# A change to a kernel

A Trainium2 kernel in raw Bass. Each change is traced through the code before it is run; then its result is given, and at the end why.

## The inputs

From the reference program:

~~~python
kernel_name = 'mk_lm_tower_d1_tok_ids256_r4_e03eda'
~~~

The reference program's inputs, by name, type and shape:

~~~text
x: int32 [4, 512]
mask_BSS_b0_1: bool [4, 512, 512]
fside_BSS_rel_dist: float32 [4, 512, 512]
L0_tok_atom_embed: float32 [100, 64]
L0_tok_neighbor_embed: float32 [100, 64]
L0_tok_w_rd: float32 [64]
L0_tok_w1: float32 [128, 64]
L0_tok_b1: float32 [64]
L0_tok_gamma: float32 [64]
L0_tok_beta: float32 [64]
L0_tok_w2: float32 [64, 64]
L0_tok_b2: float32 [64]
L0_attn_pos_phases: float32 [4096, 32]
L0_attn_window_deltas: float32 [5]
L0_attn_mc_w: float32 [64, 64]
L0_attn_mc_b: float32 [64]
L0_attn_hop_w1: float32 [96, 64]
L0_attn_hop_b1: float32 [64]
L0_attn_hop_w2: float32 [64, 132]
L0_attn_hop_b2: float32 [132]
L0_attn_cpe_w: float32 [64, 32]
L0_attn_cpe_b: float32 [32]
L0_attn_ve_w: float32 [64, 64]
L0_attn_ve_b: float32 [64]
L0_attn_kce_w: float32 [64, 64]
L0_attn_kce_b: float32 [64]
L0_attn_ksk_w1: float32 [128, 64]
L0_attn_ksk_b1: float32 [64]
L0_attn_ksk_w2: float32 [64, 32]
L0_attn_ksk_b2: float32 [32]
L0_attn_sg_w1: float32 [64, 32]
L0_attn_sg_b1: float32 [32]
L0_attn_sg_w2: float32 [32, 1]
L0_attn_sg_b2: float32 [1]
L0_attn_ln_g: float32 [64]
L0_attn_ln_b: float32 [64]
L0_attn_out_w: float32 [64, 64]
L0_attn_out_b: float32 [64]
L0_ffn_Wg: float32 [64, 8]
L0_ffn_bg: float32 [8]
L0_ffn_W1: float32 [8, 64, 128]
L0_ffn_b1: float32 [8, 128]
L0_ffn_W2: float32 [8, 128, 64]
L0_ffn_b2: float32 [8, 64]
~~~

## The kernel

This version passes the check below. Parts that the changes do not touch are left out, as marked.

~~~python
from contextlib import ExitStack
import numpy as np
import concourse.bass as bass
from concourse import mybir
F32 = mybir.dt.float32
F32R = mybir.dt.float32r
BF16 = mybir.dt.bfloat16
U8 = mybir.dt.uint8
I8 = mybir.dt.int8
I32 = mybir.dt.int32
ALU = mybir.AluOpType
ACT = mybir.ActivationFunctionType
AX_X = mybir.AxisListType.X
P = 128
B, L, D = 4, 512, 64
NG, NH_ = 2, 2
NC = L // P
ATOMS = 100
PH, H, W = 32, 4, 5
E, HID = 8, 128
SGH = 32
EPS = 1e-5
BIG = 2.0 ** 100
PI = float(np.float32(np.pi))
TWO_PI = 6.283185
C1 = 6.28125
C2 = float(2 * np.pi - 6.28125)
ROUND = 1.5 * 2.0 ** 23
RS_BITS, RS_A, RS_B, RS_C, RS_D = 1595601536.0, -2.42901563461125, 1.2658638376298397, 1.3383844523617254, 1.1492265884538582
MASK_ROWS = 32
BIAS_AT, MASK_AT = D, D + MASK_ROWS
HB = 6
VK = 2 * (2 * D + PH)
EARLY = [("atom_T1", D + 1, ATOMS), ("neigh_T", D, ATOMS), ("w1a_b1", D + 1, D), ("w1b", D, D),
         ("w_rd", D, 1), ("part_id", P, 1), ("pick", B, B)]
FOLD = [("ident", P, P), ("gamma", P, 1), ("beta", P, 1), ("w2_bd", P, P), ("b2_rows", P, D), ("tri", P, P),
# ... lines 37 to 39 left out
LATE = [("pp_T", PH, L), ("hop1x_bd", P, P), ("hop1p", PH, P), ("hop_b1", P, 1), ("ksk1x_bd", P, P),
# ... lines 41 to 43 left out
FFN = [("wg_bd", P, 2 * E), ("bg", P, E), ("e_w1", P, E * HID), ("e_w2", P, E * D), ("e_b2", P, D),
       ("tie", P, E)]
ORDER = ("T0 T0 T0 T0 T1 T1 T0 T0 T1 T0 T1 P0 P0 T1 P0 T1 Q0 P0 T1 W0 P0 Q0 P1 Q0 P1 Q0 Q0 Q0 P1 C0 Q0 Q0 P1 C0 "
# ... lines 47 to 49 left out
def follow(stages):
    running = {}
    for name in ORDER:
        if name not in running:
            running[name] = stages[name[0]](int(name[1]))
        next(running[name])
def offsets(table):
    at, out = 0, {}
    for name, rows, cols in table:
        out[name] = (rows, at, at + cols)
        at += cols
    return out, at
def tower(nc, ids, dist, mask, early, folded, late, ffn, mrows, out):
    early_at, early_n = offsets(EARLY)
# ... lines 64 to 66 left out
    with ExitStack() as ctx:
        def sb(name, shape, dt=F32):
            return ctx.enter_context(nc.sbuf_tensor(name, shape, dt))
        def sem(name):
            return ctx.enter_context(nc.semaphore(name))
        bank = [ctx.enter_context(nc.psum_tensor(f"bank{i}", [P, 512], F32)) for i in range(8)]
# ... lines 73 to 76 left out
        def view(tile, table):
            return {k: tile[0:r, a:b] for k, (r, a, b) in table.items()}
        K = view(early_sb, early_at) | view(late_sb, late_at) | view(ffn_sb, ffn_at) | view(fold_sb, fold_at)
# ... lines 80 to 84 left out
        PM = P + NH_
# ... lines 86 to 101 left out
        NA = NC * PH + W
# ... lines 103 to 143 left out
        wtmp = sb("wtmp", [P, 32, W])
        wden = sb("wden", [P, 32])
        csum = sb("csum", [P, 2, 32])
        wscr = sb("wscr", [P, 5, 32])
        gcr = sb("gcr", [P, NG, 8])
        phi = sb("phi", [P, 32])
        mag = sb("mag", [P, 32])
        thn = sb("thn", [P, 8, H * PH])
        thn_flat = thn[:, :, :].rearrange("p t q -> p (t q)")
# ... lines 153 to 158 left out
        dist_flat = dist_sb[:, :, :, :].rearrange("p b c l -> p (b c l)")
        q_t = dist_flat[:, 0:1024].rearrange("p (c f i) -> p c f i", f=NH_, i=P)
        k_t = dist_flat[:, 1024:2048].rearrange("p (c f i) -> p c f i", f=NH_, i=P)
        s_m = dist_flat[:, 2048:3072].rearrange("p (a k f i) -> p a k f i", a=2, k=2, i=P)
        state = dist_flat[:, 3072:3072 + 3 * P].rearrange("p (c d) -> p c d", d=P)
        comb = dist_flat[:, 3584:4096].rearrange("p (c f d) -> p c f d", f=NH_, d=D)
# ... lines 165 to 187 left out
        names = """spin_set pos_set ones_set w1_centred w2_centred out_centred tables_mm tables_set ids_set spread_mm onehot_set neigh_mm neigh_set diag_off
# ... lines 189 to 191 left out
            center_mm center_set center_tanh st_mm st_set kq_tanh st_tanh gate_set gate_mm gate_read
            w_pre w_exp at_arg at_set kph_abs_set k_feat th_sum th_even th_set tha_set sin_set cos_set q_sum phi_set mag_set q_cos q_sin
            ktr_mm ktr_set qtr_mm qtr_set s_mm s_masked state_mm state_set out_mm comb_sq var_mm var_read values_set th_base gcr_set stored_q
            cct_set attn_mm h3_set tok_mean_set hx_set
            x2_sq x2_scaled x2_hi first_best x2t_mm x2t_set xhl_set xp1_mm xp1_set score_mm score_read mask_set xp2_mm xp2_set w1_hi w1_lo
            hid_mm hid_set y_base b2_hi b2_lo y_mm y_copied yt_mm y_set""".split()
        S = {n: sem(n) for n in names}
# ... lines 199 to 204 left out
        def v8(t):
            return t.rearrange("p c f d -> p (c f) d")
        def bc(t, n):
            return t.unsqueeze(2).broadcast_to([P, t.shape[1], n])
        def bc_rows(t, n):
            return t.unsqueeze(2).broadcast_to([t.shape[0], t.shape[1], n])
        def rows_bc(t, n):
            return t.unsqueeze(1).broadcast_to([P, n, t.shape[1]])
        def b3(i):
            return bank[i][:, :].rearrange("p (t d) -> p t d", d=D)
        def with_mean(n):
            return bank[5 + 2 * n][:, 0:2 * PM].rearrange("p (c d) -> p c d", d=PM)
        def rows_of(n):
            return with_mean(n)[:, :, 0:P].rearrange("p c (f d) -> p c f d", d=D)
        def means_of(n):
            return with_mean(n)[:, :, P:PM]
        def pair(t, c):
            return t[:, c, :, :].rearrange("p f d -> p (f d)")
        def hid_rows(at):
            return bank[first_bank[at] if at < 3 else hid_bank[at % 3]][:, :]
        def flat(t):
            return t.rearrange("p a b -> p (a b)")
        def values(g):
            return vk[:, g, :, 2 * D:4 * D].rearrange("p c (f d) -> p c f d", d=D)
        @block.sync
        def _(sp):
            sp.dma_start(ids_sb, ids).then_inc(ids_in, 16)
            sp.dma_start(early_sb[:, :], early).then_inc(early_in, 16)
            def load_pair(g):
                at = slice(2 * g * (NC * L // 4), (2 * g + 2) * (NC * L // 4))
                sp.dma_start(mask_in[:, 2 * g:2 * g + 2], mask[:, at].rearrange("p (b c l) -> p b c l", b=2, c=NC)).then_inc(masks_in[g], 16)
                for b in (2 * g, 2 * g + 1):
                    sp.dma_start(dist_sb[:, b], dist[b].rearrange("p (c j) -> p c j", c=NC)).then_inc(dist_in[b], 16)
# ... lines 238 to 291 left out
            def project(g):
                if g:
                    yield
                yield
                yield
                yield
                yield
                yield
            def queries(g):
                for _ in range(8):
                    yield
            def chunks(g):
                for _ in range(9):
                    yield
            def weights(g):
                yield
            def experts(g):
                for _ in range(25):
                    yield
            follow({"T": token, "P": project, "Q": queries, "C": chunks, "W": weights, "X": experts})
        @block.scalar
        def _(act):
# ... lines 314 to 393 left out
            def queries(g):
                act.wait_ge(S["w_pre"], g + 1)
                nc.scalar.activation(wexp[:], wexp[:], ACT.Exp).then_inc(S["w_exp"], 1)
                yield
                def magnitudes():
                    act.wait_ge(S["kq_tanh"], g + 1)
                    act.wait_ge(S["st_tanh"], g + 1)
                    if g:
                        act.wait_ge(S["k_feat"], 2 * g)
                    nc.scalar.activation(kph_abs[:], kph[:, g], ACT.Abs).then_inc(S["kph_abs_set"], 1)
                if g == 0:
                    magnitudes()
                yield
                if g:
                    magnitudes()
                act.wait_ge(S["kph_abs_set"], g + 1)
                for k in range(2):
# ... lines 411 to 420 left out
                act.wait_ge(S["at_arg"], g + 1)
                nc.scalar.activation(wscr[:, 3], wscr[:, 2], ACT.Arctan).then_inc(S["at_set"], 1)
                if g:
                    for t in range(2, 8):
# ... lines 425 to 449 left out
            def chunks(g):
                for k in range(2):
                    act.wait_ge(S["ktr_mm"], 2 * g + k + 1)
                    if g:
                        act.wait_ge(S["out_mm"], NC * g)
                    nc.scalar.copy(k_t[:, 2 * k:2 * k + 2].rearrange("p c f i -> p (c f i)"),
                                   bank[4 + k][:, :]).then_inc(S["ktr_set"], 1)
                yield
                for k in range(2):
                    act.wait_ge(S["qtr_mm"], 2 * g + k + 1)
                    nc.scalar.copy(q_t[:, 2 * k:2 * k + 2].rearrange("p c f i -> p (c f i)"),
                                   bank[6 + k][:, :]).then_inc(S["qtr_set"], 1)
                yield
                yield
                yield
                yield
                yield
                act.wait_ge(S["out_mm"], NC * (g + 1))
                if g:
                    act.wait_ge(S["var_mm"], g)
                    act.wait_ge(S["attn_mm"], 2 * g)
                nc.scalar.activation(sq_c[:, :], bank[7][:, :], ACT.Square, scale=D ** -0.5).then_inc(S["comb_sq"], 1)
                nc.scalar.copy(cc_t[:, :], bank[7][:, :]).then_inc(S["cct_set"], 1)
                yield
                yield
                act.wait_ge(S["h3_set"], g + 1)
                nc.scalar.activation(sq[:, :, 0:D], v8(h3[:, g]), ACT.Square, scale=D ** -0.5).then_inc(S["x2_sq"], 1)
                yield
            def weights(g):
                act.wait_ge(ffn_in, 32)
                nc.scalar.copy(eb2[picked, 0:D], K["e_b2"][picked, :]).then_inc(S["b2_hi"], 1)
                nc.scalar.copy(w1lo[:, :], rest_in).then_inc(S["w1_hi"], 1)
                nc.scalar.copy(w1hi[:, :], K["e_w1"]).then_inc(S["w1_hi"], 1)
                yield
            def experts(g):
# ... lines 485 to 503 left out
                def copy_y(k):
                    act.wait_ge(S["y_mm"], 8 * g + 4 * k + 4)
                    if g:
                        act.wait_ge(S["yt_mm"], k + 1)
                    if g and k:
                        for n in range(2):
                            nc.scalar.copy(y_t[:, k, 2 * P * n:2 * P * (n + 1)], bank[2][:, 2 * P * n:2 * P * (n + 1)]).then_inc(S["y_copied"], 1)
                    else:
                        nc.scalar.copy(y_t[:, k], bank[2][:, :]).then_inc(S["y_copied"], 1)
                for n in range(19):
                    if n == 10:
                        copy_y(0)
                    if n < 16:
                        at = 16 * g + n
                        act.wait_ge(S["hid_mm"], at + 1)
                        if at >= HB:
                            act.wait_ge(S["y_mm"], (at - HB) // 2 + 1)
                        nc.scalar.activation(hid[:, at % HB], hid_rows(at), ACT.Gelu).then_inc(S["hid_set"], 1)
                    if n == 18 and g == 0:
                        copy_y(1)
# ... lines 524 to 529 left out
        def _(pe):
            ident = K["ident"]
            def spin_products(n, i):
                for _ in range(n):
                    nc.tensor.matmul(bank[i][:, :], spin[:, 0:P], spin[:, :], start=True, stop=True)
            def fold():
                pe.wait_ge(fold_in, 16)
                nc.tensor.matmul(bank[3][:, 0:P], K["kce_T_bd"], K["ksk1c_bd"], start=True, stop=True)
                nc.tensor.matmul(bank[3][:, P:P + 1], K["ksk1c_dup"], K["kce_b"], start=True, stop=True)
                nc.tensor.matmul(bank[3][:, P + 64:P + 64 + D], K["ln_b"], K["out_w"], start=True,
                                 stop=True).then_inc(S["fold_mm"], 1)
            def token(g):
                if g == 0:
                    def spread(n):
                        nc.tensor.matmul(bank[n][0:ATOMS, :], pick_bf[:, n * ATOMS:(n + 1) * ATOMS], ids_bf[:, :],
                                         start=True, stop=True).then_inc(S["spread_mm"], 1)
# ... lines 546 to 561 left out
                for t in range(8):
                    at = (8 * g + t) * P
                    mm = nc.tensor.matmul(b3(5 if g == 0 else 7)[:, t], onehot[:, at:at + P], tables[:, D:2 * D],
                                          start=True, stop=True)
                mm.then_inc(S["neigh_mm"], 1)
# ... lines 567 to 570 left out
                def rows(f):
                    return bank[4][f * D:(f + 1) * D, :]
# ... lines 573 to 620 left out
            def project(g):
# ... lines 622 to 634 left out
                def joint(c, i):
                    if g:
                        nc.tensor.matmul(bank[i][:, 0:VK], ident[:, 0:1].broadcast_to([P, P]), K["vk_b"], start=True, stop=False)
                        pe.wait_ge(S["xt_set"], 2)
                    nc.tensor.matmul(bank[i][:, 0:VK], x_t[:, c * P:(c + 1) * P], K["vk_bd"], start=(g == 0),
                                     stop=True).then_inc(S["vk_mm"], 1)
                def hop_and_gate():
                    pe.wait_ge(S["xt_set"], g + 1)
                    nc.tensor.matmul(bank[1][:, :], K["hop1x_bd"], x_t[:, :], start=False, stop=True).then_inc(S["hop_mm"], 1)
                    if g:
                        pe.wait_ge(S["center_set"], 2 * g)
                    nc.tensor.matmul(bank[2][0:2 * SGH, :], K["sg1_bd"], x_t[:, :], start=True,
                                     stop=True).then_inc(S["sg_mm"], 1)
                def storage():
                    i = ksk_bank[g]
                    nc.tensor.matmul(bank[i][:, :], K["ksk1x_bd"], x_t[:, :], start=True, stop=False)
                    pe.wait_ge(S["cx_set"], g + 1)
                    nc.tensor.matmul(bank[i][:, :], wk_bd[:, :], cx[:, :], start=False, stop=True).then_inc(S["ksk_mm"], 1)
                def last_joints():
                    for c, i in ((2, 3), (3, 0)):
                        pe.wait_ge(S["vk_set"], NC * g + c - 1)
                        joint(c, i)
# ... lines 657 to 694 left out
                def center(k, i):
                    for c in (0, 1):
                        mm = nc.tensor.matmul(bank[i][:, c * 256:(c + 1) * 256],
                                              hop_g[:, (2 * k + c) * P:(2 * k + c + 1) * P], K["hop2c_bd"],
                                              start=True, stop=True)
                    mm.then_inc(S["center_mm"], 1)
# ... lines 701 to 711 left out
                pe.wait_ge(S["gate_set"], g + 1)
                nc.tensor.matmul(bank[0][:, 0:8], K["tri"], gate[:, g], start=True, stop=True)
                for n in range(1, NC):
                    mm = nc.tensor.matmul(bank[0][:, 2 * n:8], ones[:, 0:P], gate[:, g, 0:8 - 2 * n], start=False,
# ... lines 716 to 718 left out
            def queries(g):
                for _ in range(8):
                    yield
            def chunks(g):
# ... lines 723 to 734 left out
                        mm = nc.tensor.transpose(bank[4 + k][:, t * P:(t + 1) * P], feat[:, g, 1, 4 * k + t], ident)
                    mm.then_inc(S["ktr_mm"], 1)
                yield
                if g == 0:
                    pe.wait_ge(S["ksk_set"], NG)
                    pe.wait_ge(S["q_cos"], 2)
                    spin_products(2, 7)
                pe.wait_ge(S["q_sum"], 2 * g + 2)
                pe.wait_ge(S["stored_q"], g + 1)
                if g:
                    pe.wait_ge(S["state_set"], 3 * g)
                    pe.wait_ge(S["tok_mean_set"], g)
                else:
                    pe.wait_ge(S["h1_norm"], NG)
                    pe.wait_ge(S["h_mean_set"], NG)
                for k in range(2):
                    for t in range(4):
                        mm = nc.tensor.transpose(bank[6 + k][:, t * P:(t + 1) * P], feat[:, g, 0, 4 * k + t], ident)
                    mm.then_inc(S["qtr_mm"], 1)
                yield
                def scores(c):
                    at = g * NC + c
                    pe.wait_ge(S["qtr_set"], 2 * g + c // 2 + 1)
                    pe.wait_ge(S["ktr_set"], 2 * g + 2)
                    if g:
                        pe.wait_ge(S["hid_set"], 2)
                    if c:
                        pe.wait_ge(S["s_masked"], 2 * at - 1)
                    lo, hi = slice(0, D), slice(D, P)
                    nc.tensor.matmul(bank[4][:, 0:2 * P], k_t[lo, c, 0], q_t[lo, c].rearrange("p f i -> p (f i)"),
                                     start=True, stop=True).then_inc(S["s_mm"], 1)
                    if c:
                        pe.wait_ge(S["s_masked"], 2 * at)
                    for f in range(NH_):
                        mm = nc.tensor.matmul(bank[5][:, f * P:(f + 1) * P], k_t[hi, c, f], q_t[hi, c, f], start=True, stop=True)
                    mm.then_inc(S["s_mm"], 1)
                def chunk_state(c):
                    pe.wait_ge(S["state_set"], 3 * g + c) if c else pe.wait_ge(S["qtr_set"], 2 * g + 1)
                    if c == 0:
                        pe.wait_ge(S["values_set"], g + 1)
                    nc.tensor.matmul(bank[6][0:D, 0:P], feat[:, g, 1, 2 * c, 0:D], vk[:, g, c, 0:P], start=True, stop=True)
                    for f in range(NH_):
                        mm = nc.tensor.matmul(bank[6][D:P, f * D:(f + 1) * D], feat[:, g, 1, 2 * c + f, D:P],
                                              values(g)[:, c, f], start=True, stop=True)
                    mm.then_inc(S["state_mm"], 1)
                def out_rows(c, f):
                    return bank[7][f * D:(f + 1) * D, c * P:(c + 1) * P]
                def outputs(c):
                    if c == 0:
                        pe.wait_ge(S["qtr_set"], 2 * g + 2)
                    if g == 0 and c == 3:
                        pe.wait_ge(S["center_set"], 2 * NG)
                        spin_products(1, 2)
                    pe.wait_ge(S["s_masked"], 2 * (g * NC + c + 1))
                    if c:
                        pe.wait_ge(S["state_set"], 3 * g + c)
                    for f in range(NH_):
                        nc.tensor.matmul(out_rows(c, f), vk[:, g, c, f * D:(f + 1) * D], s_m[:, c % 2, 0, f],
                                         start=True, stop=False, skip_group_check=True)
                    for f in range(NH_):
                        mm = nc.tensor.matmul(out_rows(c, f), values(g)[:, c, f], s_m[:, c % 2, 1, f],
                                              start=False, stop=(c == 0), skip_group_check=True)
                    if c:
                        for f in range(NH_):
                            mm = nc.tensor.matmul(out_rows(c, f), state[:, c - 1, f * D:(f + 1) * D], q_t[:, c, f],
                                                  start=False, stop=True, skip_group_check=True)
                    mm.then_inc(S["out_mm"], 1)
                scores(0)
                yield
                for c in range(NC):
                    if c + 1 < NC:
                        scores(c + 1)
                        chunk_state(c)
                    outputs(c)
                    if c < NC - 1:
                        yield
                yield
                if g == 0:
                    spin_products(3, 2)
                pe.wait_ge(S["comb_sq"], g + 1)
                for c in range(NC):
                    mm = nc.tensor.matmul(bank[4][:, c * NH_:(c + 1) * NH_], sq_c[:, c * P:(c + 1) * P], K["half_ones"],
                                          start=True, stop=True)
                mm.then_inc(S["var_mm"], 1)
                pe.wait_ge(S["cct_set"], g + 1)
                pe.wait_ge(S["out_centred"], 2)
                for c in range(NC):
                    mm = nc.tensor.matmul(with_mean(c // 2)[:, c % 2], cc_t[:, c * P:(c + 1) * P], outw_ext[:, :],
                                          start=True, stop=True)
                    if c % 2:
                        mm.then_inc(S["attn_mm"], 1)
                yield
                yield
            def weights(g):
                yield
            def experts(g):
                i = x_bank[g]
                if g == 0:
# ... lines 833 to 864 left out
                def first_product(n):
                    nc.tensor.matmul(hid_rows(n), w1hi[:, n * HID:(n + 1) * HID], xp1[0][:, 0:512], start=True, stop=False)
# ... lines 867 to 897 left out
                def hidden(n):
                    k, e = n // E, n % E
                    if n == 0:
                        pe.wait_ge(S["xp2_set"], 2 * g + 1)
                    if n == E or (n == 4 and g == 0):
                        pe.wait_ge(S["xp2_set"], 2 * g + 2)
                    if n >= 3 or g:
                        pe.wait_ge(S["hid_set"], 16 * g + n - 2)
                    o = hid_rows(16 * g + n)
                    toks = slice(k * 512, (k + 1) * 512)
                    if g or n >= 3:
                        nc.tensor.matmul(o, w1hi[:, e * HID:(e + 1) * HID], xp1[g][:, toks], start=True, stop=False)
                    nc.tensor.matmul(o, w1lo[:, e * HID:(e + 1) * HID], xp2[g][:, toks], start=False,
                                     stop=True).then_inc(S["hid_mm"], 1)
                def back(n):
                    k, e = n // E, n % E
                    at = 16 * g + n
                    if e == 0:
                        if g or k:
                            pe.wait_ge(S["y_copied"], 2 * g + k)
                        pe.wait_ge(S["b2_lo"], 1)
                        nc.tensor.matmul(bank[2][:, :], eb2[picked, :], xp2[g][picked, k * 512:(k + 1) * 512],
                                         start=True, stop=False)
                    pe.wait_ge(S["hid_set"], at + 2)
                    for j in range(2):
                        mm = nc.tensor.matmul(bank[2][j * D:(j + 1) * D, :], K["e_w2"][:, (e + j) * D:(e + j + 1) * D],
                                              hid[:, (at + j) % HB], start=False, stop=(e == E - 2))
                    mm.then_inc(S["y_mm"], 1)
                def turn(k):
                    pe.wait_ge(S["y_copied"], 2 * g + k + 1)
                    if g == 0:
                        pe.wait_ge(S["state_set"], 3 * NG)
                        pe.wait_ge(S["score_read"], NG)
                        pe.wait_ge(S["tok_mean_set"], NG)
                    for c in range(4):
                        mm = nc.tensor.transpose(bank[turn_bank[g] + k][:, c * P:(c + 1) * P], y_t[:, k, c * P:(c + 1) * P], ident)
                    mm.then_inc(S["yt_mm"], 1)
                def last_turn():
                    pe.wait_ge(S["y_set"], 2)
                    for n in range(2):
                        pe.wait_ge(S["y_copied"], 4 + n)
                        for c in (2 * n, 2 * n + 1):
                            mm = nc.tensor.transpose(bank[5 + n][:, c * P:(c + 1) * P], y_t[:, 1, c * P:(c + 1) * P], ident)
                        mm.then_inc(S["yt_mm"], 1)
# ... lines 942 to 945 left out
                for n in range(19):
                    if n < 16 and (g or n < 4):
                        hidden(n)
                    elif n < 16 and n % 2 == 0:
# ... lines 950 to 964 left out
        def _(dve):
            steps = [0]
            def link(ins):
                steps[0] += 1
                ins.then_inc(dve_step, 1)
                dve.wait_ge(dve_step, steps[0])
            def magnitude(dst, src):
                return nc.vector.tensor_scalar(dst.bitcast(I32), src.bitcast(I32), 0x7FFFFFFF, None, ALU.bitwise_and)
            def rsqrt(out_ap, n, source=rs_v):
                v, a, u, y = source[:, 0:n], rs_a[:, 0:n], rs_u[:, 0:n], rs_y[:, 0:n]
                link(nc.vector.tensor_scalar(y.bitcast(I32), v.bitcast(I32), -0.5, RS_BITS, ALU.mult, ALU.add))
                link(nc.vector.tensor_tensor(a, y, y, ALU.mult))
                link(nc.vector.tensor_tensor(u, a, v, ALU.mult))
                link(nc.vector.scalar_tensor_tensor(out=a, in0=u, scalar=RS_A, in1=u, op0=ALU.add, op1=ALU.mult))
                link(nc.vector.scalar_tensor_tensor(out=u, in0=a, scalar=RS_C, in1=u, op0=ALU.add, op1=ALU.add))
                link(nc.vector.scalar_tensor_tensor(out=a, in0=a, scalar=RS_B, in1=u, op0=ALU.add, op1=ALU.mult))
                link(nc.vector.scalar_tensor_tensor(out=out_ap, in0=a, scalar=RS_D, in1=y, op0=ALU.add, op1=ALU.mult))
            def variance(squares):
                link(nc.vector.tensor_reduce(rs_v[:, 0:8], squares[:, :, :], AX_X, ALU.add))
            def tok_tables():
                dve.wait_ge(S["pos_set"], 1)
                link(nc.vector.reciprocal(invpos[:, :], invpos[:, :]))
                dve.wait_ge(ids_in, 16)
                nc.vector.tensor_copy(ids_bf[:, :], ids_sb).then_inc(S["ids_set"], 1)
# ... lines 989 to 997 left out
                def onehot_rows(n):
                    dve.wait_ge(S["spread_mm"], n + 1)
                    nc.vector.tensor_scalar(onehot[:, n * 512:(n + 1) * 512], bank[n][0:ATOMS, :],
                                            K["part_id"][0:ATOMS, :], None, ALU.is_equal).then_inc(S["onehot_set"], 1)
# ... lines 1002 to 1007 left out
            def centred_token_weights():
                halves = K["w2_bd"].rearrange("p (b d) -> p b d", d=D)
                link(nc.vector.tensor_reduce(w2_mean[:, :], halves, AX_X, ALU.add))
                link(nc.vector.tensor_scalar(w2_mean[:, :], w2_mean[:, :], 1.0 / D, None, ALU.mult))
                nc.vector.tensor_tensor(w2c_bd[:, :].rearrange("p (b d) -> p b d", d=D), halves, bc(w2_mean[:, :], D),
                                        ALU.subtract).then_inc(S["w2_centred"], 1)
                link(nc.vector.tensor_reduce(shift[:, 0:1], K["b2_rows"], AX_X, ALU.add))
                link(nc.vector.tensor_scalar(shift[:, 0:1], shift[:, 0:1], 1.0 / D, None, ALU.mult))
                nc.vector.tensor_scalar(b2c_rows[:, :], K["b2_rows"], shift[:, 0:1], None,
                                        ALU.subtract).then_inc(S["w2_centred"], 1)
            def residual(g):
                dve.wait_ge(S["fused_set"], 1)
                dve.wait_ge(S["xt_mm"], g + 1)
                dve.wait_ge(S["h_set"], g + 1)
                dve.wait_ge(S["x_set"], g + 1)
                link(nc.vector.tensor_tensor(v8(x[:, g]), v8(h[:, g]), v8(x[:, g]), ALU.add))
                nc.vector.tensor_tensor(v8(x[:, g]), v8(x[:, g]), rows_bc(row_bias[:, :], 8),
                                        ALU.add).then_inc(S["hx_set"], 1)
            def mask_batch(b):
                dve.wait_ge(dist_in[b], 16)
                dve.wait_ge(S["diag_off"], NC * (b + 1))
                for k in range(2):
                    rows = slice(2 * k, 2 * k + 2)
                    nc.vector.tensor_tensor(dist_sb[:, b, rows], dist_sb[:, b, rows], mask_sb[:, b, rows],
                                            ALU.mult).then_inc(S["dist_masked"], 1)
# ... lines 1033 to 1049 left out
            def centred_values():
                for wide in (K["vk_bd"], K["vk_b"]):
                    blocks = wide[:, 0:4 * D].rearrange("p (k d) -> p k d", d=D)
                    link(nc.vector.tensor_reduce(vk_mean[:, :], blocks, AX_X, ALU.add))
                    link(nc.vector.tensor_scalar(vk_mean[:, :], vk_mean[:, :], -1.0 / D, None, ALU.mult))
                    link(nc.vector.tensor_tensor(blocks, blocks, bc(vk_mean[:, :], D), ALU.add))
            def fused_biases():
                dve.wait_ge(S["fold_mm"], 1)
                link(nc.vector.tensor_tensor(row_bias[:, :], bank[3][:, P + 64:P + 64 + D], K["out_b"], ALU.add))
                link(nc.vector.tensor_reduce(shift[:, 1:2], row_bias[:, :], AX_X, ALU.add))
                link(nc.vector.tensor_scalar(shift[:, 1:2], shift[:, 1:2], 1.0 / D, None, ALU.mult))
                nc.vector.tensor_scalar(row_bias[:, :], row_bias[:, :], shift[:, 1:2], None,
                                        ALU.subtract).then_inc(S["fused_set"], 1)
                nc.vector.tensor_tensor(ksk_bias[:, :], bank[3][:, P:P + 1], K["ksk_b1"], ALU.add)
                nc.vector.tensor_copy(wk_bd[:, :], bank[3][:, 0:P]).then_inc(S["fold_set"], 1)
            def weight_parts():
                link(nc.vector.tensor_scalar(outw_g[:, :], K["out_bd"], K["ln_g"], None, ALU.mult))
                halves = outw_g[:, :].rearrange("p (b d) -> p b d", d=D)
                link(nc.vector.tensor_reduce(out_mean[:, :], halves, AX_X, ALU.add))
                nc.vector.tensor_scalar(out_mean[:, :], out_mean[:, :], 1.0 / D, None, ALU.mult).then_inc(S["out_centred"], 1)
                link(nc.vector.tensor_tensor(shift[:, 0:1], shift[:, 0:1], shift[:, 1:2], ALU.add))
                dve.wait_ge(S["out_centred"], 1)
                nc.vector.tensor_tensor(halves, halves, bc(out_mean[:, :], D), ALU.subtract).then_inc(S["out_centred"], 1)
            def expert_parts():
                dve.wait_ge(S["b2_hi"], 1)
                nc.vector.tensor_tensor(eb2[picked, D:2 * D], K["e_b2"][picked, :], eb2[picked, 0:D].bitcast(F32),
                                        ALU.subtract).then_inc(S["b2_lo"], 1)
                dve.wait_ge(S["w1_hi"], 1)
                nc.vector.tensor_tensor(w1lo[0:MASK_AT, :], rest_in[0:MASK_AT, :], w1lo[0:MASK_AT, :].bitcast(F32),
                                        ALU.subtract).then_inc(S["w1_lo"], 1)
            def token(g):
# ... lines 1081 to 1100 left out
                for n in range(2):
                    ins = nc.vector.tensor_tensor(h[:, g, 2 * n:2 * n + 2], rows_of(n),
                                                  b2c_rows[:, :].unsqueeze(1).unsqueeze(1).broadcast_to([P, 2, NH_, D]), ALU.add)
                ins.then_inc(S["h_set"], 1)
                if g == 0:
# ... lines 1106 to 1116 left out
            def project(g):
# ... lines 1118 to 1124 left out
                def joint(c, i):
                    dve.wait_ge(S["vk_mm"], NC * g + c + 1)
                    nc.vector.tensor_tensor(vk[:, g, c], bank[i][:, 0:VK], K["vk_b"], ALU.add).then_inc(S["vk_set"], 1)
# ... lines 1128 to 1146 left out
                if g == 0:
                    yield
                gate2 = gate[:, g].rearrange("p (c f) -> p c f", f=2).unsqueeze(3).broadcast_to([P, NC, NH_, D])
                dve.wait_ge(S["gate_set"], g + 1)
                dve.wait_ge(S["vk_set"], NC * (g + 1))
# ... lines 1152 to 1165 left out
            def queries(g):
                link(nc.vector.tensor_scalar(wden[:, :], tg[:, g, 0:32], 1.1, None, ALU.add))
                link(nc.vector.tensor_tensor(wden[:, :], wden[:, :], wden[:, :], ALU.mult))
                link(nc.vector.tensor_scalar(wden[:, :], wden[:, :], 1e-6, None, ALU.add))
                link(nc.vector.reciprocal(wden[:, :], wden[:, :]))
                nc.vector.tensor_tensor(wexp[:], wden[:, :].unsqueeze(2).broadcast_to([P, 32, W]),
                                        rows_bc(d_exp[:, :], 32), ALU.mult).then_inc(S["w_pre"], 1)
                yield
# ... lines 1174 to 1177 left out
                nc.vector.tensor_tensor(th[:].rearrange("p (c f) (h q) -> p c (f h) q", f=2, q=PH),
                                        t_c[:, g].rearrange("p (c f) (h q) -> p c (f h) q", f=2, q=PH),
                                        half_turn[:].unsqueeze(2).broadcast_to([P, NC, 2 * H, PH]),
                                        ALU.add).then_inc(S["th_base"], 1)
                yield
                dve.wait_ge(S["w_exp"], g + 1)
                nc.vector.tensor_reduce(wden[:, :], wexp[:], AX_X, ALU.add)
                link(nc.vector.tensor_tensor(wtmp[:], wexp[:], rows_bc(ang_cos[:, NC * PH:], 32), ALU.mult))
                nc.vector.tensor_reduce(csum[:, 0], wtmp[:], AX_X, ALU.add)
                link(nc.vector.tensor_tensor(wexp[:], wexp[:], rows_bc(ang_sin[:, NC * PH:], 32), ALU.mult))
                link(nc.vector.tensor_reduce(csum[:, 1], wexp[:], AX_X, ALU.add))
                link(nc.vector.tensor_tensor(wscr[:, 0:2], csum[:], csum[:], ALU.mult))
                link(nc.vector.tensor_tensor(wscr[:, 0], wscr[:, 0], wscr[:, 1], ALU.add))
                nc.vector.tensor_scalar(rs_q[:, 0:32], wscr[:, 0], 1e-30, None, ALU.max)
                link(nc.vector.tensor_scalar(rs_q[:, 32:40], gsum[:, g], 1.0, float(PH), ALU.max, ALU.mult))
                yield
                if g == 0:
                    rsqrt(rs_w[:, 0:40], 40, rs_q)
                if g == 0:
                    nc.vector.tensor_copy(gcr[:, g], rs_w[:, 32:40]).then_inc(S["gcr_set"], 1)
                link(nc.vector.tensor_tensor(wscr[:, 0], wscr[:, 0], rs_w[:, 0:32], ALU.mult))
                link(magnitude(wscr[:, 1], csum[:, 0]))
                link(nc.vector.scalar_tensor_tensor(out=wscr[:, 1], in0=wscr[:, 1], scalar=1e-30, in1=wscr[:, 0],
                                                    op0=ALU.add, op1=ALU.add))
                link(nc.vector.reciprocal(wscr[:, 1], wscr[:, 1]))
                nc.vector.tensor_tensor(wscr[:, 2], csum[:, 1], wscr[:, 1], ALU.mult).then_inc(S["at_arg"], 1)
                link(nc.vector.tensor_scalar(wden[:, :], wden[:, :], 1e-6, float(H * np.sqrt(PH)), ALU.add, ALU.mult))
                link(nc.vector.reciprocal(wden[:, :], wden[:, :]))
                nc.vector.tensor_tensor(mag[:, :], wscr[:, 0], wden[:, :], ALU.mult).then_inc(S["mag_set"], 1)
                if g == 0:
                    dve.wait_ge(S["k_feat"], 2 * g + 1)
                    dve.wait_ge(S["gcr_set"], g + 1)
                    stored_q = feat[:, g, 0, :, D:P]
                    nc.vector.tensor_tensor(stored_q, stored_q, bc(gcr[:, g], D), ALU.mult).then_inc(S["stored_q"], 1)
                yield
                link(nc.vector.tensor_scalar(wscr[:, 4], csum[:, 0], 0.0, None, ALU.is_lt))
                dve.wait_ge(S["at_set"], g + 1)
                link(nc.vector.tensor_scalar(wscr[:, 1], wscr[:, 3], -4.0 / np.pi, 1.0, ALU.mult, ALU.add))
                link(nc.vector.tensor_tensor(wscr[:, 1], wscr[:, 1], wscr[:, 4], ALU.mult))
                nc.vector.scalar_tensor_tensor(out=phi[:, :], in0=wscr[:, 3], scalar=2.0 / np.pi,
                                               in1=wscr[:, 1], op0=ALU.mult, op1=ALU.add).then_inc(S["phi_set"], 1)
                dve.wait_ge(S["phi_set"], g + 1)
                dve.wait_ge(S["th_base"], g + 1)
                for k in range(2):
                    t3 = th[:, 4 * k:4 * k + 4].rearrange("p t (h q) -> p (t h) q", q=PH)
                    nc.vector.tensor_tensor(t3, t3, bc(phi[:, 16 * k:16 * k + 16], PH), ALU.add).then_inc(S["th_sum"], 1)
                yield
                for k in range(2):
                    tiles = slice(4 * k, 4 * k + 4)
                    dve.wait_ge(S["th_sum"], 2 * g + k + 1)
                    dve.wait_ge(S["th_even"], 2 * g + k + 1)
                    nc.vector.scalar_tensor_tensor(out=th[:, tiles], in0=thn[:, tiles], scalar=2 * ROUND, in1=th[:, tiles],
                                                   op0=ALU.subtract, op1=ALU.subtract).then_inc(S["th_set"], 1)
                yield
                dve.wait_ge(S["mag_set"], g + 1)
                for k in range(2):
                    for n, trig, done in ((1, "sin_set", "q_sin"), (0, "cos_set", "q_cos")):
                        dve.wait_ge(S[trig], 2 * g + k + 1)
                        q3 = q_sc[:, n, 4 * k:4 * k + 4].rearrange("p t (h q) -> p (t h) q", q=PH)
                        nc.vector.tensor_tensor(q3, q3, bc(mag[:, 16 * k:16 * k + 16], PH), ALU.mult).then_inc(S[done], 1)
                yield
                for k in range(2):
                    tiles = slice(4 * k, 4 * k + 4)
                    dve.wait_ge(S["q_sin"], 2 * g + k + 1)
                    dve.wait_ge(S["q_cos"], 2 * g + k + 1)
                    for n in (1, 0):
                        ins = nc.vector.tensor_tensor(q_sc[:, n, tiles, 0:2 * PH], q_sc[:, n, tiles, 0:2 * PH],
                                                      q_sc[:, n, tiles, 2 * PH:4 * PH], ALU.add)
                    link(ins)
                    for n in range(2):
                        ins = nc.vector.tensor_tensor(feat[:, g, 0, tiles, n * PH:(n + 1) * PH], q_sc[:, n, tiles, 0:PH],
                                                      q_sc[:, n, tiles, PH:2 * PH], ALU.add)
                    ins.then_inc(S["q_sum"], 1)
                yield
            def chunks(g):
                tri2 = K["tri"].unsqueeze(1).broadcast_to([P, 2, P])
                def masked(c):
                    at = g * NC + c
                    for k in range(2):
                        dve.wait_ge(S["s_mm"], 2 * at + k + 1)
                        if at >= 2:
                            dve.wait_ge(S["out_mm"], at - 1)
                        nc.vector.tensor_tensor(s_m[:, c % 2, k], bank[4 + k][:, 0:2 * P].rearrange("p (f l) -> p f l", f=2),
                                                tri2, ALU.mult).then_inc(S["s_masked"], 1)
                def chunk_state(c):
                    dve.wait_ge(S["state_mm"], 3 * g + c + 1)
                    if c == 0:
                        if g:
                            dve.wait_ge(S["out_mm"], NC * g)
                        nc.vector.tensor_copy(state[:, 0], bank[6][:, 0:P]).then_inc(S["state_set"], 1)
                    else:
                        dve.wait_ge(S["state_set"], 3 * g + c)
                        nc.vector.tensor_tensor(state[:, c], bank[6][:, 0:P], state[:, c - 1],
                                                ALU.add).then_inc(S["state_set"], 1)
                yield
                yield
                masked(0)
                yield
                for c in range(1, NC):
                    masked(c)
                    chunk_state(c - 1)
                    yield
                if g:
                    residual(1)
                yield
                dve.wait_ge(S["var_mm"], g + 1)
                variances = rs_v[:, 0:8] if g else rs_q[:, 40:48]
                nc.vector.tensor_scalar(variances, bank[4][:, 0:8], EPS, None, ALU.add).then_inc(S["var_read"], 1)
                dve.wait_ge(S["var_read"], g + 1)
                if g:
                    rsqrt(st_c[:, :], 8)
                else:
                    rsqrt(rs_w[:, :], 48, rs_q)
                    nc.vector.tensor_copy(gcr[:, 1], rs_w[:, 32:40]).then_inc(S["gcr_set"], 1)
                norm = st_c[:, :] if g else rs_w[:, 40:48]
                yield
                for n in range(2):
                    dve.wait_ge(S["attn_mm"], 2 * g + n + 1)
                    factor = norm[:, 4 * n:4 * n + 4].rearrange("p (c f) -> p c f", f=NH_).unsqueeze(3).broadcast_to([P, 2, NH_, D])
                    ins = nc.vector.tensor_tensor(comb[:, 2 * n:2 * n + 2], rows_of(n), factor, ALU.mult)
                link(ins)
                dve.wait_ge(S["hx_set"], g + 1)
                nc.vector.tensor_tensor(v8(h3[:, g]), v8(comb[:]), v8(x[:, g]), ALU.add).then_inc(S["h3_set"], 1)
                for n in range(2):
                    part = slice(4 * n, 4 * n + 4)
                    ins = nc.vector.tensor_tensor(tok_mean[:, g, part].rearrange("p (c f) -> p c f", f=NH_), means_of(n),
                                                  norm[:, part].rearrange("p (c f) -> p c f", f=NH_), ALU.mult)
                link(ins)
                dve.wait_ge(S["h_mean_set"], g + 1)
                nc.vector.scalar_tensor_tensor(out=tok_mean[:, g], in0=tok_mean[:, g], scalar=shift[:, 0:1], in1=h_mean[:, g],
                                               op0=ALU.add, op1=ALU.add).then_inc(S["tok_mean_set"], 1)
                yield
            def weights(g):
                yield
            def experts(g):
# ... lines 1313 to 1353 left out
                yield
                def output(k, at, count, tiles):
                    dve.wait_ge(S["yt_mm"], count)
                    cols = slice((tiles.start - 4 * k) * P, (tiles.stop - 4 * k) * P)
                    yt = bank[at][:, cols].rearrange("p (c j d) -> p j c d", j=2, d=D)
                    dve.wait_ge(S["y_base"], g + 1)
                    link(nc.vector.tensor_tensor(v8(h[:, g])[:, tiles], yt[:, 1], v8(h[:, g])[:, tiles], ALU.add))
                    nc.vector.tensor_tensor(v8(h[:, g])[:, tiles], yt[:, 0], v8(h[:, g])[:, tiles],
                                            ALU.add).then_inc(S["y_set"], 1)
# ... lines 1363 to 1378 left out
def kernel(x, mask_BSS_b0_1, fside_BSS_rel_dist, L0_tok_atom_embed, L0_tok_neighbor_embed, L0_tok_w_rd, L0_tok_w1,
# ... lines 1380 to 1388 left out
    row = lambda t: np.tile(arr(t)[None, :], (P, 1))
    col = lambda t, n=1: np.tile(arr(t).reshape(-1), n)[:, None]
    def bd(w):
        w = arr(w)
        o = np.zeros((2 * w.shape[0], 2 * w.shape[1]), f)
        o[:w.shape[0], :w.shape[1]] = w
        o[w.shape[0]:, w.shape[1]:] = w
        return o
    def pack(table, parts):
        at, n = offsets(table)
        o = np.zeros((P, n), f)
        for name, (rows, a, b) in at.items():
            o[:rows, a:b] = parts[name]
        return o
# ... lines 1403 to 1412 left out
    parts = {
        "gamma": col(L0_tok_gamma, 2), "beta": col(L0_tok_beta, 2),
        "w2_bd": bd(L0_tok_w2), "b2_rows": row(L0_tok_b2), "ident": np.eye(P, dtype=f),
        "tri": np.triu(np.ones((P, P), f)),
        "half_ones": (np.arange(P)[:, None] // D == np.arange(NH_)[None, :]).astype(f),
        "pp_T": pp.T, "pp_tok": pp.reshape(NC, P, PH).transpose(1, 0, 2).reshape(P, NC * PH),
# ... lines 1419 to 1429 left out
        "ln_g": col(L0_attn_ln_g, 2), "out_bd": bd(L0_attn_out_w), "ln_b": np.tile(col(L0_attn_ln_b), (1, P)),
# ... lines 1431 to 1435 left out
    ffn = pack(FFN, {
        "wg_bd": bd(L0_ffn_Wg), "bg": row(L0_ffn_bg), "e_w1": np.tile(e_w1, (2, 1)),
        "e_w2": arr(L0_ffn_W2).transpose(1, 0, 2).reshape(HID, E * D), "e_b2": e_b2,
        "tie": np.tile(np.arange(E, 0, -1, dtype=f)[None, :], (P, 1))})
# ... lines 1440 to 1449 left out
    args = [nc.dram_tensor(f"in_{k}", a.shape, mybir.dt.from_np(a.dtype), kind="ExternalInput").ap()
            for k, a in arrays.items()]
    out = nc.dram_tensor("out", (B, L, D), F32, kind="ExternalOutput").ap()
# ... lines 1453 to 1456 left out
~~~

## The check

Each version is built for the chip and then run in the instruction-level simulator with its race detector on. The run must end, and the outputs must be finite and agree with the reference within bounds. A version can fail by a data race, a semaphore race, a deadlock, NaN or inf, wrong values, a read of memory that it has not written, or a refusal by the build. The simulator fills memory that was never written with NaN and refuses most reads of bytes that still belong to an earlier tile.

## Change 1, to the kernel above

~~~diff
--- before.py
+++ after.py
@@ -758,15 +758,14 @@
                     pe.wait_ge(S["ktr_set"], 2 * g + 2)
                     if g:
                         pe.wait_ge(S["hid_set"], 2)
-                    if c:
-                        pe.wait_ge(S["s_masked"], 2 * at - 1)
+                    if c >= 2:
+                        pe.wait_ge(S["s_masked"], at - 1)
                     lo, hi = slice(0, D), slice(D, P)
-                    nc.tensor.matmul(bank[4][:, 0:2 * P], k_t[lo, c, 0], q_t[lo, c].rearrange("p f i -> p (f i)"),
-                                     start=True, stop=True).then_inc(S["s_mm"], 1)
-                    if c:
-                        pe.wait_ge(S["s_masked"], 2 * at)
+                    i = 4 + c % 2
+                    nc.tensor.matmul(bank[i][:, 0:2 * P], k_t[lo, c, 0], q_t[lo, c].rearrange("p f i -> p (f i)"),
+                                     start=True, stop=True)
                     for f in range(NH_):
-                        mm = nc.tensor.matmul(bank[5][:, f * P:(f + 1) * P], k_t[hi, c, f], q_t[hi, c, f], start=True, stop=True)
+                        mm = nc.tensor.matmul(bank[i][:, (2 + f) * P:(3 + f) * P], k_t[hi, c, f], q_t[hi, c, f], start=True, stop=True)
                     mm.then_inc(S["s_mm"], 1)
                 def chunk_state(c):
                     pe.wait_ge(S["state_set"], 3 * g + c) if c else pe.wait_ge(S["qtr_set"], 2 * g + 1)
@@ -785,7 +784,7 @@
                     if g == 0 and c == 3:
                         pe.wait_ge(S["center_set"], 2 * NG)
                         spin_products(1, 2)
-                    pe.wait_ge(S["s_masked"], 2 * (g * NC + c + 1))
+                    pe.wait_ge(S["s_masked"], g * NC + c + 1)
                     if c:
                         pe.wait_ge(S["state_set"], 3 * g + c)
                     for f in range(NH_):
@@ -800,10 +799,12 @@
                                                   start=False, stop=True, skip_group_check=True)
                     mm.then_inc(S["out_mm"], 1)
                 scores(0)
+                scores(1)
                 yield
                 for c in range(NC):
+                    if c + 2 < NC:
+                        scores(c + 2)
                     if c + 1 < NC:
-                        scores(c + 1)
                         chunk_state(c)
                     outputs(c)
                     if c < NC - 1:
@@ -1250,15 +1251,15 @@
                     ins.then_inc(S["q_sum"], 1)
                 yield
             def chunks(g):
-                tri2 = K["tri"].unsqueeze(1).broadcast_to([P, 2, P])
+                tri4 = K["tri"].unsqueeze(1).broadcast_to([P, 4, P])
                 def masked(c):
                     at = g * NC + c
-                    for k in range(2):
-                        dve.wait_ge(S["s_mm"], 2 * at + k + 1)
-                        if at >= 2:
-                            dve.wait_ge(S["out_mm"], at - 1)
-                        nc.vector.tensor_tensor(s_m[:, c % 2, k], bank[4 + k][:, 0:2 * P].rearrange("p (f l) -> p f l", f=2),
-                                                tri2, ALU.mult).then_inc(S["s_masked"], 1)
+                    dve.wait_ge(S["s_mm"], at + 1)
+                    if c >= 2 or g:
+                        dve.wait_ge(S["out_mm"], at - 1)
+                    nc.vector.tensor_tensor(s_m[:, c % 2].rearrange("p k f i -> p (k f) i"),
+                                            bank[4 + c % 2][:, :].rearrange("p (t l) -> p t l", l=P),
+                                            tri4, ALU.mult).then_inc(S["s_masked"], 1)
                 def chunk_state(c):
                     dve.wait_ge(S["state_mm"], 3 * g + c + 1)
                     if c == 0:
@@ -1272,10 +1273,12 @@
                 yield
                 yield
                 masked(0)
+                masked(1)
                 yield
                 for c in range(1, NC):
-                    masked(c)
                     chunk_state(c - 1)
+                    if c + 1 < NC:
+                        masked(c + 1)
                     yield
                 if g:
                     residual(1)
~~~

### Trace

1. Hunks in order.
 - `scores`: both score products go to bank `4 + c % 2`. The low product takes columns 0:256 and the high ones take 256:384 and 384:512. `s_mm` is incremented once per chunk. The wait becomes `s_masked >= at - 1`, for `c >= 2` only.
 - `outputs`: waits on `s_masked >= g*NC + c + 1`.
 - PE loop: `scores(0)` and `scores(1)` come first, then `scores(c + 2)`.
 - DVE `masked`: one 512-column multiply with `tri4`, one `s_masked` increment, and the `out_mm` wait when `c >= 2 or g`.
 - DVE loop: `masked(0)` and `masked(1)`, then `chunk_state(c-1)` before `masked(c+1)`.

2. Semaphore counts for g=0.
 - PE increments `s_mm` to 1 and 2, and DVE waits for 1 and 2. `s_masked` becomes 1, then 2.
 - `scores(2)` has at=2 and waits for 1, which means `masked(0)` has read bank 4.
 - `scores(3)` waits for 2, which means bank 5 has been read.
 - For g=1, `scores(2)` has at=6 and waits for 5. Four came from g=0 and the fifth is `masked(0)` of g=1. `scores(3)` waits for 6.
 - The counts agree with the banks.

3. Is `scores(1)` safe without an `s_masked` wait? It writes bank 5. `pe.wait_ge(S["ktr_set"], 2 * g + 2)` means ACT has copied both banks 4 and 5. `masked(0)` reads bank 4 only, so it does not meet this write. The old `scores(0)` already wrote bank 5 at this point of the order.

4. Slots of `s_m`.
 - In g=0, `masked(2)` waits for `out_mm >= 1` and `masked(3)` for `out_mm >= 2`, so the reader two chunks back is done.
 - In g=1, `masked(0)` has at=4 and waits for 3, so `outputs(2)` of g=0, slot 0's last reader, is done. `masked(1)` has at=5 and waits for 4, which covers slot 1's reader.
 - In g=0 the slots overlie old distance columns 2048:3072. The write of slot 1 follows `s_mm >= 2`, so it follows every earlier PE read, because matmuls complete in program order. Other readers of those columns are not all printed.

5. Can the new order deadlock?
 - PE segment 4 runs `scores(2)` (needs `masked(0)`), `chunk_state(0)` (needs `qtr_set`) and `outputs(0)` (needs `s_masked` 1).
 - DVE segment 4 runs `chunk_state(0)` (needs that `state_mm`) and `masked(2)` (needs `s_mm` 3 and `out_mm` 1). PE supplies all of these without needing anything from DVE segment 4.
 - PE segment 5 runs `scores(3)` on `s_masked` 2 (already from DVE segment 3), then `chunk_state(1)` and `outputs(1)` on `state_set` 1. DVE segment 5 then gets `state_mm` 2, `s_mm` 4 and `out_mm` 2.
 - PE segment 6 needs `state_set` 2 and `s_masked` 3. PE segment 7 needs `state_set` 3 and `s_masked` 4. DVE gives all of these.
 - For g=1, `masked(1)` needs `out_mm` 4, from the earlier group.
 - No cycle appears. Any left-out wait on `s_mm` or `s_masked` with old doubled counts cannot be checked; the partly left-out `chunks` lines are among them.

6. Layout and operands. `s_m[:, c % 2]` is [P, 2, 2, 128], rearranged to [P, 4, 128]. The bank view is [P, 4, 128] and `tri4` is [P, 4, 128]. Blocks 0 and 1 are k=0 with f=0, 1; blocks 2 and 3 are k=1 with f=0, 1. The high products land at `(2 + f) * P`, so each block reaches its old place. There is one PSUM input, the output is fp32 in SBUF, and 512 columns fill exactly one bank. The values agree.

7. Do the repeated `start=True` matmuls spoil a neighbour? Each clears `has_written` for the whole bank but leaves the data, and each score group is a single matmul with `stop=True`. Nothing accumulates later, so the low product in 0:256 keeps its data.

8. Which rows of the array does each product use?
 - `lo, hi = slice(0, D), slice(D, P)`. `k_t[lo, c, 0]` with `q_t[lo, c]` contracts over partitions 0:64, so it sits in row tile 0. `k_t[hi, c, f]` with `q_t[hi, c, f]` contracts over 64:128, so it sits in row tile 64.
 - The old code sent the low tile to `bank[4]` and the high tile to `bank[5]` in every chunk. So no bank ever had two row tiles in flight.
 - The new code sends both to `bank[i]`, output partitions 0:128 in each case, with no wait between them.

9. Does PE program order close this? The Trainium skill (TensorE: Matmul & The Clock Gate) says matmuls start and finish in program order, but those in different row groups run at the same time, a few nanoseconds apart. The low product streams 256 columns, so the first high product starts while it is still writing. The PSUM page of the skill says different row tiles may not access one bank at the same time, that software must order them, and that two such writes into one bank and quadrant raise `PSUM_COLLISION`. Disjoint columns do not help, because the conflict is by bank and quadrant. The removed `pe.wait_ge(S["s_masked"], 2 * at)` stood between low and high, and nothing replaces it.

10. Does the passing code do this elsewhere? `outputs` and `chunk_state` contract over 128 partitions for most products and split by output partition. Those are column tiles, which may share a bank. The printed lines show no two 64-row tiles sharing a bank. The conflict is therefore new, and it occurs already at `scores(0)` of g=0 in bank 4.

11. Are the remaining neighbours safe? `var_mm` in bank 4 follows `comb_sq`, which follows all of `out_mm` and hence every `masked`. `attn_mm` in bank 5 follows the same chain. `chunk_state` still waits for `state_set` before rewriting bank 6.

12. Weighing. Counts, slots, layout and progress all hold. The one fault is the unordered pair of writes from row tiles 0 and 64 into one bank, which is met in the first chunk on every schedule. The forecast is a PSUM bank conflict, reported as a race. The doubt is whether the check models row-tile concurrency; without that, the printed arithmetic would give right results.

Verdict before the run: it fails with a data race (chance of passing: 40 in 100).

### Result

The version failed with a data race.

~~~text
PsumBankConflict: PSUM bank conflict (core 0): PE WRITE(bank4) and the earlier PE WRITE(bank4) both use PSUM bank 4, partitions 0-31, and nothing orders them: the earlier instruction is PE instruction #206 and engine PE is only synchronized with PE instructions through #201. PSUM collision: two Tensor Engine matmuls from different row tiles (stationary operands at SBUF partitions 0 and 64, tiling mode 64x128) write the same PSUM bank quadrant (partitions 0-127 and 0-127) without ordering. The PE array runs different row tiles of one tiling mode concurrently; on trn2 this is NRT error 1004 (PSUM_COLLISION) at 4 or more fp32 columns per matmul and silently wrong sums at 1-2 columns.
Prior Instruction I-715 :  PE Matmult wait:S[ktr_set]>=2 out=[dt.float32@bank4_set:[[512, 128], [1, 256]]] in=[dt.float32@dist_sb_set:[[8192, 64], [1, 256]], dt.float32@dist_sb_set+1024:[[8192, 64], [1, 128]]] start_tensor_calc=True stop_tensor_calc=True tile_size=(64, 128) tile_position=(0, 0) 
Current Instruction I-716 :  PE Matmult out=[dt.float32@bank4_set+256:[[512, 128], [1, 128]]] in=[dt.float32@dist_sb_set+524288:[[8192, 64], [1, 128]], dt.float32@dist_sb_set+525312:[[8192, 64], [1, 128]]] start_tensor_calc=True stop_tensor_calc=True tile_size=(64, 128) tile_position=(64, 0) 
~~~

## Trying a fix

Steps 8 and 9 found this: I-715 is the low product (tile row 0), I-716 the first high one (row 64), both in `bank4`. High must wait for low's completion; an `s_mm` increment on low, waited on by PE, supplies that and keeps the merged bank and multiply.

~~~diff
--- before.py
+++ after.py
@@ -764,5 +764,6 @@
                     i = 4 + c % 2
                     nc.tensor.matmul(bank[i][:, 0:2 * P], k_t[lo, c, 0], q_t[lo, c].rearrange("p f i -> p (f i)"),
-                                     start=True, stop=True)
+                                     start=True, stop=True).then_inc(S["s_mm"], 1)
+                    pe.wait_ge(S["s_mm"], 2 * at + 1)
                     for f in range(NH_):
                         mm = nc.tensor.matmul(bank[i][:, (2 + f) * P:(3 + f) * P], k_t[hi, c, f], q_t[hi, c, f], start=True, stop=True)
@@ -1255,5 +1256,5 @@
                 def masked(c):
                     at = g * NC + c
-                    dve.wait_ge(S["s_mm"], at + 1)
+                    dve.wait_ge(S["s_mm"], 2 * at + 2)
                     if c >= 2 or g:
                         dve.wait_ge(S["out_mm"], at - 1)
~~~

Before chunk `at`, `s_mm` stands at `2 * at`; low makes it `2 * at + 1`, which releases the high pair, and the last high product makes `2 * at + 2`, which releases `masked`. Low needs nothing from high, so the wait cannot lock. A bank is reused only after `s_masked`, hence after both high products. The main risk is a left-out wait that still expects two `s_masked` increments per chunk; it would stall, but none is printed. Chance of passing: 85 in 100.

The patched version passed the check.

The run confirms that PE's wait for low's completion removes the conflict; the patched version was not run on a chip. The patch cures the fault: low has finished writing before the first high product starts. It gives up the overlap of low and high and the single `s_mm` increment per chunk. Separate banks for the two row tiles, as in the old code, would also remove the conflict. The forecast's left-out `s_masked` wait was a guess; no stall occurred.

## Why change 1 failed

The Trainium skill's PSUM page gives the rule: two row tiles may not write one bank and quadrant at once, disjoint columns or not, and software must order them. Before the change, low went to `bank[4]` and high to `bank[5]`, so the separate banks protected each chunk. The fault is real on a chip too: the page reports the collision error measured for such pairs (this kernel not run there).

The trace in hindsight. The forecast before the run of change 1 was right, with the right cause; steps 8 and 9 decided it.

Step 9 is false where it offers the removed `2 * at` wait as one that "stood between low and high" in every chunk: it was guarded by `if c:`, so nothing stood there in `scores(0)`, where the failure fell. For later chunks it did stand there, but it awaited the read of the previous chunk's bank 5, not low's completion.

Step 10 understates with "for most products": every printed product of `outputs` and `chunk_state` contracts over 128 partitions.

The result settles the doubt in step 12: the checker does model row-tile concurrency. Step 4's other readers and step 5's other waits rested on left-out lines. The patched version's pass shows no fault there, with `s_masked` still raised once per chunk; its `s_mm` is back at two per chunk, so it does not test a left-out wait against the single count.

To carry over. When matmuls are merged into one PSUM bank, compare the start partitions of their stationary operands: products in different row tiles of one tiling mode, such as 64-row products at partitions 0 and 64, that write the same quadrant need separate banks, or a wait on completion or an explicit drain between them, even with disjoint columns.
